# Third split-precision pair tile in the layer-0 sum, with the partial-sum tiles moved into the layer-0 filter buffer

A Trainium2 kernel in raw Bass, reviewed for correctness before it was run.

## The reference

~~~python
import numpy as np
import jax
import jax.numpy as jnp
def _softmax(x, axis=-1):
    return jax.nn.softmax(x, axis=axis)
def _gelu(x):
    return jax.nn.gelu(x, approximate=True)
def _silu(x):
    return jax.nn.silu(x)
def _sigmoid(x):
    return jax.nn.sigmoid(x)
def _layernorm(x, axis=-1, eps=1e-05):
    m = jnp.mean(x, axis=axis, keepdims=True)
    v = jnp.var(x, axis=axis, keepdims=True)
    return (x - m) / jnp.sqrt(v + eps)
def _scatter_add(tgt, idx, src, axis=0):
    return tgt.at[idx].add(src)
def _segment_sum(src, seg, n):
    return jax.ops.segment_sum(src, seg, n)
kernel_name = 'mk_dlrm_tower_d1_rec_r8_8ad175'
def setup_inputs(seed: int=0):
    np.random.seed(seed)
    _w = jnp.asarray
    def _rec_inputs():
        import jax
        import jax.numpy as jnp
        _tk = jax.random.key(seed)
        dense_ctx = jax.random.normal(jax.random.fold_in(_tk, 190), (1024, 16), jnp.float32)
        ids = jnp.stack([jax.random.randint(jax.random.fold_in(_tk, 200 + f), (1024,), 0, v, jnp.int32) for f, v in enumerate([12500, 125000, 125000, 1250, 1250, 1250, 1250, 1250, 12500, 125000, 12500, 12500, 1250, 1000, 1250, 12500, 12500, 125000, 125000, 125000, 1000, 1000, 125000, 1250, 125000, 1000, 12500, 125000, 125000, 125000, 125000, 1250, 1250, 1250, 1000, 1250, 1250, 125000, 125000])], axis=1)
        tbl_0 = 0.05 * jax.random.normal(jax.random.fold_in(_tk, 500 + 0), (12500, 16), jnp.float32)
        tbl_1 = 0.05 * jax.random.normal(jax.random.fold_in(_tk, 500 + 1), (125000, 16), jnp.float32)
        tbl_2 = 0.05 * jax.random.normal(jax.random.fold_in(_tk, 500 + 2), (125000, 16), jnp.float32)
        tbl_3 = 0.05 * jax.random.normal(jax.random.fold_in(_tk, 500 + 3), (1250, 16), jnp.float32)
        tbl_4 = 0.05 * jax.random.normal(jax.random.fold_in(_tk, 500 + 4), (1250, 16), jnp.float32)
        tbl_5 = 0.05 * jax.random.normal(jax.random.fold_in(_tk, 500 + 5), (1250, 16), jnp.float32)
        tbl_6 = 0.05 * jax.random.normal(jax.random.fold_in(_tk, 500 + 6), (1250, 16), jnp.float32)
        tbl_7 = 0.05 * jax.random.normal(jax.random.fold_in(_tk, 500 + 7), (1250, 16), jnp.float32)
        tbl_8 = 0.05 * jax.random.normal(jax.random.fold_in(_tk, 500 + 8), (12500, 16), jnp.float32)
        tbl_9 = 0.05 * jax.random.normal(jax.random.fold_in(_tk, 500 + 9), (125000, 16), jnp.float32)
        tbl_10 = 0.05 * jax.random.normal(jax.random.fold_in(_tk, 500 + 10), (12500, 16), jnp.float32)
        tbl_11 = 0.05 * jax.random.normal(jax.random.fold_in(_tk, 500 + 11), (12500, 16), jnp.float32)
        tbl_12 = 0.05 * jax.random.normal(jax.random.fold_in(_tk, 500 + 12), (1250, 16), jnp.float32)
        tbl_13 = 0.05 * jax.random.normal(jax.random.fold_in(_tk, 500 + 13), (1000, 16), jnp.float32)
        tbl_14 = 0.05 * jax.random.normal(jax.random.fold_in(_tk, 500 + 14), (1250, 16), jnp.float32)
        tbl_15 = 0.05 * jax.random.normal(jax.random.fold_in(_tk, 500 + 15), (12500, 16), jnp.float32)
        tbl_16 = 0.05 * jax.random.normal(jax.random.fold_in(_tk, 500 + 16), (12500, 16), jnp.float32)
        tbl_17 = 0.05 * jax.random.normal(jax.random.fold_in(_tk, 500 + 17), (125000, 16), jnp.float32)
        tbl_18 = 0.05 * jax.random.normal(jax.random.fold_in(_tk, 500 + 18), (125000, 16), jnp.float32)
        tbl_19 = 0.05 * jax.random.normal(jax.random.fold_in(_tk, 500 + 19), (125000, 16), jnp.float32)
        tbl_20 = 0.05 * jax.random.normal(jax.random.fold_in(_tk, 500 + 20), (1000, 16), jnp.float32)
        tbl_21 = 0.05 * jax.random.normal(jax.random.fold_in(_tk, 500 + 21), (1000, 16), jnp.float32)
        tbl_22 = 0.05 * jax.random.normal(jax.random.fold_in(_tk, 500 + 22), (125000, 16), jnp.float32)
        tbl_23 = 0.05 * jax.random.normal(jax.random.fold_in(_tk, 500 + 23), (1250, 16), jnp.float32)
        tbl_24 = 0.05 * jax.random.normal(jax.random.fold_in(_tk, 500 + 24), (125000, 16), jnp.float32)
        tbl_25 = 0.05 * jax.random.normal(jax.random.fold_in(_tk, 500 + 25), (1000, 16), jnp.float32)
        tbl_26 = 0.05 * jax.random.normal(jax.random.fold_in(_tk, 500 + 26), (12500, 16), jnp.float32)
        tbl_27 = 0.05 * jax.random.normal(jax.random.fold_in(_tk, 500 + 27), (125000, 16), jnp.float32)
        tbl_28 = 0.05 * jax.random.normal(jax.random.fold_in(_tk, 500 + 28), (125000, 16), jnp.float32)
        tbl_29 = 0.05 * jax.random.normal(jax.random.fold_in(_tk, 500 + 29), (125000, 16), jnp.float32)
        tbl_30 = 0.05 * jax.random.normal(jax.random.fold_in(_tk, 500 + 30), (125000, 16), jnp.float32)
        tbl_31 = 0.05 * jax.random.normal(jax.random.fold_in(_tk, 500 + 31), (1250, 16), jnp.float32)
        tbl_32 = 0.05 * jax.random.normal(jax.random.fold_in(_tk, 500 + 32), (1250, 16), jnp.float32)
        tbl_33 = 0.05 * jax.random.normal(jax.random.fold_in(_tk, 500 + 33), (1250, 16), jnp.float32)
        tbl_34 = 0.05 * jax.random.normal(jax.random.fold_in(_tk, 500 + 34), (1000, 16), jnp.float32)
        tbl_35 = 0.05 * jax.random.normal(jax.random.fold_in(_tk, 500 + 35), (1250, 16), jnp.float32)
        tbl_36 = 0.05 * jax.random.normal(jax.random.fold_in(_tk, 500 + 36), (1250, 16), jnp.float32)
        tbl_37 = 0.05 * jax.random.normal(jax.random.fold_in(_tk, 500 + 37), (125000, 16), jnp.float32)
        tbl_38 = 0.05 * jax.random.normal(jax.random.fold_in(_tk, 500 + 38), (125000, 16), jnp.float32)
        _rk = jax.random.fold_in(_tk, 7)
        W_top1 = 0.05 * jax.random.normal(jax.random.fold_in(_tk, 801), (400, 512), jnp.float32)
        W_top2 = 0.0441942 * jax.random.normal(jax.random.fold_in(_tk, 802), (512, 256), jnp.float32)
        W_top3 = 0.0625 * jax.random.normal(jax.random.fold_in(_tk, 803), (256, 1), jnp.float32)
        b_top1 = jnp.zeros((512,), jnp.float32)
        b_top2 = jnp.zeros((256,), jnp.float32)
        return (dense_ctx, ids, tbl_0, tbl_1, tbl_2, tbl_3, tbl_4, tbl_5, tbl_6, tbl_7, tbl_8, tbl_9, tbl_10, tbl_11, tbl_12, tbl_13, tbl_14, tbl_15, tbl_16, tbl_17, tbl_18, tbl_19, tbl_20, tbl_21, tbl_22, tbl_23, tbl_24, tbl_25, tbl_26, tbl_27, tbl_28, tbl_29, tbl_30, tbl_31, tbl_32, tbl_33, tbl_34, tbl_35, tbl_36, tbl_37, tbl_38, W_top1, b_top1, W_top2, b_top2, W_top3)
    dense_ctx, ids, tbl_0, tbl_1, tbl_2, tbl_3, tbl_4, tbl_5, tbl_6, tbl_7, tbl_8, tbl_9, tbl_10, tbl_11, tbl_12, tbl_13, tbl_14, tbl_15, tbl_16, tbl_17, tbl_18, tbl_19, tbl_20, tbl_21, tbl_22, tbl_23, tbl_24, tbl_25, tbl_26, tbl_27, tbl_28, tbl_29, tbl_30, tbl_31, tbl_32, tbl_33, tbl_34, tbl_35, tbl_36, tbl_37, tbl_38, W_top1, b_top1, W_top2, b_top2, W_top3 = _rec_inputs()
    def _L0_rec_setup():
        import jax, jax.numpy as jnp
        import numpy as np
        B, F0, D = (256, 39, 16)
        CROSS = [128, 128, 128]
        key = jax.random.key(seed)
        k0, k1, k2, k3 = jax.random.split(key, 4)
        inputs = jax.random.normal(k0, (B, F0, D), dtype=jnp.float32)
        f0 = jax.random.normal(k1, (F0 * F0, CROSS[0]), dtype=jnp.float32) * 0.05
        f1 = jax.random.normal(k2, (CROSS[0] * F0, CROSS[1]), dtype=jnp.float32) * 0.05
        f2 = jax.random.normal(k3, (CROSS[1] * F0, CROSS[2]), dtype=jnp.float32) * 0.05
        return {'inputs': inputs, 'f0': f0, 'f1': f1, 'f2': f2}
    _L0_rec_all = _L0_rec_setup()
    _L0_rec_in = {k: v for k, v in _L0_rec_all.items() if k in ('f0', 'f1', 'f2')}
    del _L0_rec_all
    return {'dense_ctx': dense_ctx, 'ids': ids, 'tbl_0': tbl_0, 'tbl_1': tbl_1, 'tbl_2': tbl_2, 'tbl_3': tbl_3, 'tbl_4': tbl_4, 'tbl_5': tbl_5, 'tbl_6': tbl_6, 'tbl_7': tbl_7, 'tbl_8': tbl_8, 'tbl_9': tbl_9, 'tbl_10': tbl_10, 'tbl_11': tbl_11, 'tbl_12': tbl_12, 'tbl_13': tbl_13, 'tbl_14': tbl_14, 'tbl_15': tbl_15, 'tbl_16': tbl_16, 'tbl_17': tbl_17, 'tbl_18': tbl_18, 'tbl_19': tbl_19, 'tbl_20': tbl_20, 'tbl_21': tbl_21, 'tbl_22': tbl_22, 'tbl_23': tbl_23, 'tbl_24': tbl_24, 'tbl_25': tbl_25, 'tbl_26': tbl_26, 'tbl_27': tbl_27, 'tbl_28': tbl_28, 'tbl_29': tbl_29, 'tbl_30': tbl_30, 'tbl_31': tbl_31, 'tbl_32': tbl_32, 'tbl_33': tbl_33, 'tbl_34': tbl_34, 'tbl_35': tbl_35, 'tbl_36': tbl_36, 'tbl_37': tbl_37, 'tbl_38': tbl_38, 'W_top1': W_top1, 'b_top1': b_top1, 'W_top2': W_top2, 'b_top2': b_top2, 'W_top3': W_top3, 'L0_rec_f0': _L0_rec_in['f0'], 'L0_rec_f1': _L0_rec_in['f1'], 'L0_rec_f2': _L0_rec_in['f2']}
def reference(dense_ctx, ids, tbl_0, tbl_1, tbl_2, tbl_3, tbl_4, tbl_5, tbl_6, tbl_7, tbl_8, tbl_9, tbl_10, tbl_11, tbl_12, tbl_13, tbl_14, tbl_15, tbl_16, tbl_17, tbl_18, tbl_19, tbl_20, tbl_21, tbl_22, tbl_23, tbl_24, tbl_25, tbl_26, tbl_27, tbl_28, tbl_29, tbl_30, tbl_31, tbl_32, tbl_33, tbl_34, tbl_35, tbl_36, tbl_37, tbl_38, W_top1, b_top1, W_top2, b_top2, W_top3, L0_rec_f0, L0_rec_f1, L0_rec_f2):
    import jax
    import jax.numpy as jnp
    def _L0_rec_ref(inputs, f0, f1, f2):
        import jax, jax.numpy as jnp
        import numpy as np
        B, F0, D = (256, 39, 16)
        CROSS = [128, 128, 128]
        filters = [f0, f1, f2]
        x0 = inputs
        xk = inputs
        outs = []
        for W in filters:
            b, f, d = x0.shape
            g = xk.shape[1]
            z = jnp.einsum('bfd,bgd->bfgd', x0, xk).reshape(b, f * g, d)
            cur = jnp.einsum('bpd,pm->bmd', z, W)
            outs.append(cur)
            xk = cur
        result = jnp.concatenate(outs, axis=1)
        return jnp.sum(result, axis=-1)
    e = jnp.stack([tbl_0[ids[:, 0]], tbl_1[ids[:, 1]], tbl_2[ids[:, 2]], tbl_3[ids[:, 3]], tbl_4[ids[:, 4]], tbl_5[ids[:, 5]], tbl_6[ids[:, 6]], tbl_7[ids[:, 7]], tbl_8[ids[:, 8]], tbl_9[ids[:, 9]], tbl_10[ids[:, 10]], tbl_11[ids[:, 11]], tbl_12[ids[:, 12]], tbl_13[ids[:, 13]], tbl_14[ids[:, 14]], tbl_15[ids[:, 15]], tbl_16[ids[:, 16]], tbl_17[ids[:, 17]], tbl_18[ids[:, 18]], tbl_19[ids[:, 19]], tbl_20[ids[:, 20]], tbl_21[ids[:, 21]], tbl_22[ids[:, 22]], tbl_23[ids[:, 23]], tbl_24[ids[:, 24]], tbl_25[ids[:, 25]], tbl_26[ids[:, 26]], tbl_27[ids[:, 27]], tbl_28[ids[:, 28]], tbl_29[ids[:, 29]], tbl_30[ids[:, 30]], tbl_31[ids[:, 31]], tbl_32[ids[:, 32]], tbl_33[ids[:, 33]], tbl_34[ids[:, 34]], tbl_35[ids[:, 35]], tbl_36[ids[:, 36]], tbl_37[ids[:, 37]], tbl_38[ids[:, 38]]], axis=1)
    z = _L0_rec_ref(e, L0_rec_f0, L0_rec_f1, L0_rec_f2)
    z = z.reshape(z.shape[0], -1)
    h = jnp.concatenate([z, dense_ctx], axis=1)
    h = jnp.maximum(h @ W_top1 + b_top1, 0.0)
    h = jnp.maximum(h @ W_top2 + b_top2, 0.0)
    y = h @ W_top3
    return y
_drawn_inputs = setup_inputs
def setup_inputs(seed=0):
    import zlib
    import numpy as np
    out = dict(_drawn_inputs(seed))
    spreads = {'b_top1': (0.0, 0.538), 'b_top2': (0.0, 0.1)}
    factors = {'tbl_0': 4.306,
     'tbl_1': 4.823,
     'tbl_2': 4.381,
     'tbl_3': 4.716,
     'tbl_4': 4.804,
     'tbl_5': 4.871,
     'tbl_6': 4.808,
     'tbl_7': 4.661,
     'tbl_8': 4.846,
     'tbl_9': 4.362,
     'tbl_10': 5.03,
     'tbl_11': 4.677,
     'tbl_12': 4.305,
     'tbl_13': 4.265,
     'tbl_14': 4.706,
     'tbl_15': 4.722,
     'tbl_16': 5.013,
     'tbl_17': 4.629,
     'tbl_18': 5.098,
     'tbl_19': 5.06,
     'tbl_20': 5.049,
     'tbl_21': 4.778,
     'tbl_22': 4.655,
     'tbl_23': 4.808,
     'tbl_24': 4.325,
     'tbl_25': 4.446,
     'tbl_26': 4.833,
     'tbl_27': 4.941,
     'tbl_28': 4.747,
     'tbl_29': 4.831,
     'tbl_30': 4.837,
     'tbl_31': 4.334,
     'tbl_32': 4.696,
     'tbl_33': 4.876,
     'tbl_34': 4.776,
     'tbl_35': 4.48,
     'tbl_36': 4.864,
     'tbl_37': 4.775,
     'tbl_38': 4.77,
     'L0_rec_f1': 4.963,
     'L0_rec_f2': 8.0}
    for name, (base, spread) in spreads.items():
        noise = np.random.default_rng([zlib.crc32(name.encode()), seed]).standard_normal(out[name].shape)
        drawn = base * np.exp(spread * noise) if base else spread * noise
        out[name] = jnp.asarray(drawn.astype(out[name].dtype))
    for name, factor in factors.items():
        out[name] = (out[name] * factor).astype(out[name].dtype)
    return out
~~~

## The kernel before

This version passed the check below.

Parts that the change does not touch are left out, as marked.

~~~python
from contextlib import ExitStack
import concourse.bass as bass
from concourse import mybir
F32 = mybir.dt.float32
F32R = mybir.dt.float32r
I32 = mybir.dt.int32
ALU = mybir.AluOpType
ACT = mybir.ActivationFunctionType
AX = mybir.AxisListType
P = 128
B, NF, D = 1024, 39, 16
M = 128
BT = B // P
QG = 4
GB = P // QG
GN = GB * D
JT = GN // P
TB = P // D
TPB = QG * JT
NG = QG * BT
NT = TPB * BT
FC = NF + 1
SHIFTS = NF // 2 + 1
BLK = P // NF
KT = SHIFTS // BLK
FAR = BLK * KT
K0 = KT + 1
SEL = BLK * NF
ROW_PARTS = [(0, NF), (NF, NF), (2 * NF, NF), (SEL, P - SEL)]
EXTRA = P - SEL
FAR_TILES, FAR_FIELD = 4, NF - FAR
ROWS = [P - k if k < FAR_TILES else SEL for k in range(KT)]
FIRST_ROWS = [SEL] * KT + [2 * NF]
SPLIT = (1, 3)
COPIES = [2 if k in SPLIT else 1 for k in range(KT)]
LEFT_FIELD, LEFT_PARTNER, LEFT_RUNS = EXTRA, EXTRA + FAR, 4
LEFT_N = FAR_FIELD - LEFT_FIELD
LEFT_PAIRS = LEFT_RUNS * LEFT_N
LEFT = 3 * LEFT_PAIRS
LEFT_COPIES = 2 * LEFT_RUNS + 4
RING = 3
PART_RING = 2
PARTED = (0, 1)
NP = len(PARTED)
def ring_uses():
    uses = [(0, k) for k in range(K0)] + [(g, k) for g in range(1, NG) for k in range(KT)]
    return {u: n for n, u in enumerate(uses)}, [K0 * g + k for g, k in uses]
CH = 10
CH_F = [range(4 * c, min(4 * c + 4, NF)) for c in range(CH)]
BANKS = 6
FUSED = (1, 3, 6, 9)
SCALED = tuple(c for c in range(CH) if c not in FUSED)
NSC = len(SCALED)
HALF = 4 * (NSC // 2)
FIRST_SUM, SUM_A = HALF, HALF + 1
PLACE = {c: 4 * i + (3 if i >= NSC // 2 else 0) for i, c in enumerate(SCALED)}
PLACES = 4 * NSC + 3
FUSE = {1: 1, 3: 5, 6: 9, 9: 14}
R0, R1 = 13, 17
NST = 17
SLOTS = JT * CH
AT_SUM = [14] + [13 + 3 * k for k in range(1, K0)]
AT_MLP2 = 5
AT_X = (5, 15, 19, 23)
AT_LEFT_HIGH = 24
AT_PAIR_HIGH = (2, 4)
LOWS = ("low 0", "low 1")
POOL_STEPS = (("low 0", 2, "low 1", 3), (4, 5), ("left", "low"), ())
RT = 4
RB = TB // RT
AT_G, AT_LAST_G = CH + 2, SLOTS - 2
CUR1_RING = JT + 1
AT_SCALARS = SLOTS - 1
L2_PARTS = 3
L2_CUTS = (0, D, 28, NF)
L2_SLICES = 4
EARLY = 16
FIRST_EARLY = 4
AHEAD = 10
LAST_FIELDS, WARM_PRODUCTS = 5, 22
PART = 10
SMALL = (range(3, 6), range(6, 8), range(12, 15), range(20, 22), range(23, 26, 2), range(31, 34), range(34, 37))
SMALL_FIELDS = [f for fs in SMALL for f in fs]
NS = len(SMALL)
PLACE_OF = {f: n for n, f in enumerate(SMALL_FIELDS)}
LARGE = [f for f in range(NF) if f not in SMALL_FIELDS]
LARGE_EARLY = [f for f in LARGE if f < NF - LAST_FIELDS]
LARGE_LAST = [f for f in LARGE if f >= NF - LAST_FIELDS]
ROUND = 1.5 * 2 ** 23
def g_tiles(n):
    if n < NG - 1:
        return range(JT * n, JT * (n + 1))
    return range(NT - JT, NT - 1) if n == NG - 1 else range(NT - 1, NT)
def small_bank_uses():
    uses = [("scalars", 0), ("scalars", 1)]
    for g in range(NG):
# ... lines 97 to 104 left out
    uses += [("G", NG - 1), ("G", NG)]
    return {u: n for n, u in enumerate(uses)}
def sum_bank_uses():
    uses = [("sum", 0)]
# ... lines 109 to 119 left out
    uses += [("G", NG - 1), ("G", NG), ("l2", BT - 1, 0)]
    return {u: n for n, u in enumerate(uses)}
def bank_uses():
    uses = []
# ... lines 124 to 134 left out
RING_USE, READ_BY = ring_uses()
BANK_USES = bank_uses()
BANK = {u: n % BANKS for n, u in enumerate(BANK_USES)}
BANK_PREVIOUS = {u: BANK_USES[n - BANKS] for n, u in enumerate(BANK_USES) if n >= BANKS}
S_USE = small_bank_uses()
C_USE = sum_bank_uses()
X_BEFORE = {u: sum(v[0] == "x" and S_USE[v] < n for v in S_USE) for u, n in S_USE.items()}
S_BEFORE = {u: n - X_BEFORE[u] for u, n in S_USE.items()}
# ... lines 143 to 151 left out
def build(nc, dense, ids, tables, w1, b1, w2, b2, w3, f0, f1, f2, out):
    ctx = ExitStack()
    with ctx:
        def sb(name, shape, dt=F32):
            return ctx.enter_context(nc.sbuf_tensor(name, shape, dt))
        def ps(name, cols=512):
            return ctx.enter_context(nc.psum_tensor(name, [P, cols], F32))
        def sem(name):
            return ctx.enter_context(nc.semaphore(name))
        f1_high = sb("f1_high", [P, NF, M], F32R)
        f1_low = sb("f1_low", [P, NF, M], F32R)
        f2_sb = sb("f2_sb", [P, NF, M])
        f0_sum = sb("f0_sum", [P, K0, M])
        f0_left = sb("f0_left", [LEFT, M], F32R)
        w1_sb = sb("w1_sb", [P, 3, 512])
        w1_dense = sb("w1_dense", [P, 512])
        w2_sb = sb("w2_sb", [P, 4, 256])
        w3_sb = sb("w3_sb", [P, 2])
        b1_sb = sb("b1_sb", [P, 4])
        b2_sb = sb("b2_sb", [P, 2])
        ident = sb("ident", [P, P])
        block = sb("block", [P, TB])
        half_block = sb("half_block", [P, RB])
        warm_mark = sb("warm_mark", [1, 2])
        ids_sb = sb("ids_sb", [P, BT, NF], I32)
        rows = sb("rows", [P, NF * D])
        x_seq = sb("x_seq", [P, 2, P, D])
        base = sb("base", [P, 2, GN])
        base_left, left_pairs = sb("base_left", [LEFT, GN]), sb("left_pairs", [LEFT, GN])
        shifted = sb("shifted", [P, KT - 1, GN])
        pairs = sb("pairs", [P, RING, GN])
        pairs_high = sb("pairs_high", [P, PART_RING, GN], F32R)
        pairs_low = sb("pairs_low", [P, PART_RING, GN], F32R)
        f0_high, f0_low = sb("f0_high", [P, NP, M], F32R), sb("f0_low", [P, NP, M], F32R)
        cur0_high = sb("cur0_high", [P, 2, GN], F32R)
        cur0_low = sb("cur0_low", [P, 2, GN], F32R)
        x_col = sb("x_col", [P, QG, JT, FC])
        sum_a, sum_b = sb("sum_a", [P, M]), sb("sum_b", [P, M])
        scaled_x = sb("scaled_x", [P, M, PLACES])
        cur1 = sb("cur1", [P, CUR1_RING, M])
        numbers = cur1[:].rearrange("p i m -> p (i m)")
        id_value, id_row, id_part = (numbers[:, 40 * i:40 * i + NF] for i in range(3))
        id_scaled, id_rounded = (numbers[:, 40 * i:40 * i + NF] for i in (3, 4))
        part_index, row_index = numbers[:, 200:200 + PART], numbers[:, 210:211]
        id_mask = numbers[:, 220:220 + NF * PART].rearrange("p (f c) -> p f c", c=PART)
        small_tables = scaled_x[:].rearrange("p m c -> p (m c)")[:, 0:len(SMALL_FIELDS) * PART * D]\
            .rearrange("p (f e) -> p f e", e=PART * D)
        one_hot = shifted[:].rearrange("p k n -> p (k n)")[:, 0:6 * P].rearrange("p (i n) -> p i n", i=2)
        masked = pairs[:, 0:2, 0:3 * PART * D]
        x_block = sb("x_block", [P, 2, JT, RB * FC])
        G = sb("G", [P, 2 * FC * P])
        f1_raw = G[:, 0:NF * M]
        f0_mirror = G[:, FC * P:FC * P + K0 * M].rearrange("p (k m) -> p k m", m=M)
        dense_sb = G[:, FC * P + K0 * M:FC * P + K0 * M + BT * D].rearrange("p (t c) -> p t c", t=BT)
        left_f0 = G[0:LEFT, FC * P + (K0 + 1) * M:FC * P + (K0 + 3) * M].rearrange("p (i m) -> p i m", m=M)
        z0 = sb("z0", [P, 3 * P])
        z_dense = sb("z_dense", [P, B])
        h1 = sb("h1", [P, 4, P])
        h2 = sb("h2", [P, 2, P])
        y = h1[0:1, 0, :]
        z2 = h2[:, 0, :]
        y_col = block[:, 0:BT - 1]
        Y = ps("Y", BANKS * 512)
        S = ps("S")
        C = ps("C")
        first_ids_in, ids_in, indices_made = sem("first_ids_in"), sem("ids_in"), sem("indices_made")
# ... lines 218 to 230 left out
        based = [sem("based_even"), sem("based_odd")]
        copied = [sem(f"copied{k}") for k in range(1, KT)]
        pool_copied = sem("pool_copied")
        left_f0_in, left_f0_ready = sem("left_f0_in"), sem("left_f0_ready")
        left_copied, left_made, left_high_ready = sem("left_copied"), sem("left_made"), sem("left_high_ready")
        left_low_ready = sem("left_low_ready")
        pair_high_ready, pair_low_ready, f0_parted = sem("pair_high_ready"), sem("pair_low_ready"), sem("f0_parted")
        first_pairs, pairs_ready = sem("first_pairs"), sem("pairs_ready")
        cur0_summed, cur0_high_ready, cur0_ready = sem("cur0_summed"), sem("cur0_high_ready"), sem("cur0_ready")
        c_read = sem("c_read")
        y_filled, scaled, acc_steps = sem("y_filled"), sem("scaled"), sem("acc_steps")
# ... lines 242 to 251 left out
        EXT = NF + KT - 1
        f0_ext = nc.dram_tensor("f0_ext", (EXT, EXT, M), F32).ap()
        FAR_RUNS = []
        for j, (u, v) in enumerate(((0, FAR), (NF - KT, FAR + 1 - KT))):
            row = 0
            while row < NF:
# ... lines 258 to 268 left out
        def load_f0(eng):
            for j in range(BLK):
                for lo, hi in ((0, KT * j), (KT * j, NF)):
                    if lo == hi:
                        continue
                    n, u = hi - lo, (lo - KT * j) % NF
                    k0 = 0 if j else 1
                    rows_j = slice(NF * j + lo, NF * j + hi)
                    eng.dma_start(f0_sum[rows_j, 0:KT, :], f0_rows(u, lo, n, [M, KT])).then_inc(f0_in, 16)
                    eng.dma_start(f0_mirror[rows_j, k0:KT, :],
                                  f0_rows(lo + k0, u, n, [EXT * M, KT - k0])).then_inc(f0_in, 16)
            eng.dma_start(f0_sum[SEL:P, 0:FAR_TILES, :],
                          f0_rows(FAR_FIELD, 0, EXTRA, [M, FAR_TILES])).then_inc(f0_in, 16)
            eng.dma_start(f0_mirror[SEL:P, 0:FAR_TILES, :],
                          f0_rows(0, FAR_FIELD, EXTRA, [EXT * M, FAR_TILES])).then_inc(f0_in, 16)
            for row, n, u, v in FAR_RUNS:
                eng.dma_start(f0_sum[row:row + n, KT, :], f0_rows(u, v, n)).then_inc(f0_in, 16)
                eng.dma_start(f0_mirror[row:row + n, KT, :], f0_rows(v, u, n)).then_inc(f0_in, 16)
        def load_left_f0(eng):
            for j in range(3):
# ... lines 289 to 299 left out
                else:
                    yield f, 0, n
        def load_small(eng, i):
            for f, r, n in small_parts(i):
                eng.dma_start(small_tables[r:r + n, PLACE_OF[f], :],
                              tables[f].rearrange("(a c) d -> a (c d)", c=PART)[r:r + n, :]).then_inc(small_in[i], 16)
        def every(fs):
            return slice(fs[0], fs[-1] + 1, fs.step)
        def spread_bank(i):
            return Y[:, 512 * (i % 2):512 * (i % 2) + P * len(SMALL[i])]
        def small_bank(i):
            return (Y[:, 2 * 512:3 * 512], Y[:, 3 * 512:4 * 512], S[:], C[:])[i % 4][:, 0:PART * D * len(SMALL[i])]
        def y_bank(use):
            return Y[:, 512 * BANK[use]:512 * (BANK[use] + 1)]
        def bank(t, c):
            return y_bank(("chunk", t, c))
        def g_bank(n, r):
            if r < 2:
                return (S, C)[r][:]
            return y_bank(("G", n, r)) if n < NG else bank(NT - 1, CH - 4 + r)
        def part_slot(g, i):
            return (NP * (g - 1) + i) % PART_RING
        def high_free(g, i):
            last = i - PART_RING
            return K0 * g + PARTED[last] + 1 if last >= 0 else K0 * (g - 1) + PARTED[last] + 1
        def low_free(g, i):
            if i >= PART_RING:
                return K0 * g + PARTED[i - PART_RING] + 1
            return K0 * g if part_slot(g, i) == part_slot(g - 1, 0) else K0 * (g - 1) + PARTED[i - PART_RING] + 1
        def left_x(g):
            return pairs_low[0:LEFT, part_slot(g, 0), :]
        def x_cols(bt, q):
            return x_seq[:, bt % 2, :, :].rearrange("p b d -> p (b d)")[:, GN * q:GN * (q + 1)]
        def g_half(bt):
            return G[:, (bt % 2) * (FC * P):(bt % 2 + 1) * (FC * P)].rearrange("p (f b) -> p f b", b=P)
        late = y_bank(("G", NG - 1, 3))
        def tail_bank(m):
            return (y_bank(("G", NG - 1, 2)), bank(NT - 1, 6), bank(NT - 1, 7), late)[m][:, 0:P]
        by_dim = rows[:].rearrange("p (f d) -> p d f", d=D)
        def rows_seq(bt):
            f = D if bt == 0 else 0
            return g_half(bt if bt else 1)[:, f:f + D, :]
        def row_part(lo, n, f=0, bt=0):
            return rows_seq(bt)[:, :, lo + f:lo + n], by_dim[:, :, f:n]
        FIRST_STEPS = len(ROW_PARTS) + 3
        def base_copy(eng, g, j):
            off = -KT * j % NF
            eng.dma_start(base[j * NF:(j + 1) * NF, g % 2, :], x_cols(*divmod(g, QG))[off:off + NF, :])\
               .then_inc(based[g % 2], 16)
        POOL_COPY, POOL_COPIES = KT - 1, 3
        def shift_copy(eng, g, k):
            done = pool_copied if g == 0 and k == POOL_COPY else copied[k - 1]
            cols = x_cols(*divmod(g, QG))
            r = FIRST_ROWS[k] if g == 0 or k in SPLIT else ROWS[k]
            eng.dma_start(shifted[0:r, k - 1, :], cols[k:k + r, :]).then_inc(done, 16)
            if g and k in SPLIT:
                eng.dma_start(shifted[r:ROWS[k], k - 1, :], cols[k + r:k + ROWS[k], :]).then_inc(done, 16)
        def far_copies(eng):
            cols = x_cols(0, 0)
            for j, v in enumerate((FAR, FAR + 1 - KT)):
                eng.dma_start(left_pairs[NF * j:NF * (j + 1), :], cols[v:v + NF, :]).then_inc(pool_copied, 16)
        blk = ctx.enter_context(nc.Block())
        @blk.sync
        def _(sp):
# ... lines 364 to 376 left out
            for g in range(1, NG):
# ... lines 378 to 383 left out
                if g >= 3:
                    sp.wait_ge(pairs_ready, KT * (g - 2))
                else:
                    sp.wait_ge(first_pairs, K0)
                for j in range(BLK):
                    base_copy(sp, g, j)
                sp.dma_start(base[SEL:P, g % 2, :], cols[FAR_FIELD:FAR_FIELD + EXTRA, :]).then_inc(based[g % 2], 16)
                for k in range(1, KT):
                    if g >= 2:
                        sp.wait_ge(pairs_ready, KT * (g - 2) + k + 1)
                    shift_copy(sp, g, k)
                if g >= 2:
# ... lines 396 to 425 left out
        def _(pool):
# ... lines 427 to 464 left out
            def pair(g, k):
                z = RING_USE[g, k]
                r = ROWS[k]
                read = READ_BY[z - RING]
                if read // K0 and read % K0 in PARTED:
                    pool.wait_ge(pair_low_ready, NP * (read // K0 - 1) + PARTED.index(read % K0) + 1)
                else:
                    pool.wait_ge(cur0_summed, read + 1)
                if k == 0:
                    pool.wait_ge(based[g % 2], 16 * (BLK + 1) * (g // 2 + 1) - (0 if g % 2 else 16))
# ... lines 475 to 480 left out
            def pair_low(g, i):
                k = PARTED[i]
                r = ROWS[k]
                pool.wait_ge(pair_high_ready, NP * (g - 1) + i + 1)
                if g >= 2 or i >= PART_RING:
                    pool.wait_ge(cur0_summed, low_free(g, i))
                pool.tensor_tensor(pairs_low[0:r, part_slot(g, i), :], pairs[0:r, RING_USE[g, k] % RING, :],
                                   pairs_high[0:r, part_slot(g, i), :].bitcast(F32),
                                   ALU.subtract).then_inc(pair_low_ready, 1)
            def left_products(g):
                pool.wait_ge(left_copied, 16 * LEFT_COPIES * g)
                pool.tensor_tensor(left_pairs[:], left_pairs[:], base_left[:], ALU.mult).then_inc(left_made, 1)
            def left_low(g):
                n = LEFT_PAIRS
                pool.wait_ge(left_high_ready, g)
                pool.tensor_tensor(left_x(g)[0:n, :], left_pairs[0:n, :], left_x(g)[0:n, :].bitcast(F32), ALU.subtract)\
                    .then_inc(left_low_ready, 1)
            pool.wait_ge(first_ids_in, 16)
            gather(0, LARGE_EARLY)
            pool.memset(warm_mark[:], 0.0).then_inc(warm, 1)
            gather(0, LARGE_LAST)
            pool.wait_ge(first_rows, FIRST_STEPS)
            pool.wait_ge(ids_in, 16)
            gather(1, range(FIRST_EARLY))
            pool.wait_ge(first_read, 4)
            shift_copy(pool, 0, POOL_COPY)
            far_copies(pool)
            gather(1, range(FIRST_EARLY, EARLY))
            pool.wait_ge(ones_set, 1)
            pool.wait_ge(half_ready, 1)
            spread(0)
            for g in range(NG):
                bt, q = divmod(g, QG)
                for j in range(JT):
                    t = JT * g + j
                    now = gathers_in_tile(t)
                    fs = list(now[1]) if now else []
                    if now and now[0] > 1 and now[1][0] == 0:
                        pool.wait_ge(rows_taken, len(ROW_PARTS) * (now[0] - 1))
                    if t == 0:
                        for k in PARTED:
                            pair(1, k)
                    ks = POOL_STEPS[j] if g + 1 < NG else ()
                    for i in range(max(len(ks), len(fs))):
                        if i < len(ks):
                            if ks[i] in LOWS:
                                pair_low(g + 1, LOWS.index(ks[i]))
                            elif ks[i] == "left":
                                left_products(g + 1)
                            elif ks[i] == "low":
                                left_low(g + 1)
                            else:
                                pair(g + 1, ks[i])
                        if i < len(fs):
                            gather(now[0], fs[i:i + 1])
                    if q == 1 and j >= 2 and bt + 1 < BT:
                        for part in ((0, 1), (2, 3))[j - 2]:
                            take_rows(bt + 1, part)
                    if j == JT - 1 and g + 2 < NG:
                        for k in PARTED:
                            pair(g + 2, k)
                    if j == JT - 1 and g + 1 < NG:
                        spread(g + 1)
        @blk.scalar
        def _(act):
            for i in range(1, NS, 2):
                load_small(act, i)
            for i in range(1, NS, 2):
                act.wait_ge(small_in[i], 16 * len(list(small_parts(i))))
            lo = 0
            for i, hi in enumerate(f1_cuts):
                act.dma_start(f1_raw[:, lo * M:hi * M].rearrange("p (f m) -> p f m", m=M),
                              f1.rearrange("(f g) m -> g f m", g=M)[:, lo:hi, :]).then_inc(f1_in[i], 16)
                lo = hi
            act.dma_start(dense_sb, dense.rearrange("(t p) c -> p t c", p=P)).then_inc(dense_in, 16)
            def f1_rounded(i):
                lo, hi = (0, *f1_cuts)[i], f1_cuts[i]
                act.wait_ge(f1_in[i], 16)
                act.activation(f1_high[:, lo:hi, :].rearrange("p f m -> p (f m)"), f1_raw[:, lo * M:hi * M],
                               ACT.Copy).then_inc(f1_high_ready, 1)
            def read_dense():
                act.wait_ge(dense_zero, 1)
                for h in range(2):
                    act.wait_ge(dense_filled, h + 1)
                    act.activation(z_dense[0:D, h * 512:(h + 1) * 512], Y[0:D, (4 + h) * 512:(5 + h) * 512],
                                   ACT.Copy).then_inc(dense_read, 1)
            f1_rounded(0)
            f1_rounded(1)
# ... lines 569 to 575 left out
                act.wait_ge(first_filled, i + 1)
                act.activation(x_seq[:, 0, 0:GB, 4 * i:4 * i + 4],
                               Y[:, 512 * i:512 * (i + 1)].rearrange("p (d b) -> p b d", d=4)[:, 0:GB, :],
                               ACT.Copy).then_inc(first_read, 1)
            act.wait_ge(first_read, 4)
            base_copy(act, 0, 2)
            for k in (1, 3):
                shift_copy(act, 0, k)
            for i in range(4):
                act.activation(x_seq[:, 0, GB:P, 4 * i:4 * i + 4],
                               Y[:, 512 * i:512 * (i + 1)].rearrange("p (d b) -> p b d", d=4)[:, GB:P, :],
                               ACT.Copy).then_inc(rest_read, 1)
            f1_rounded(2)
            read_dense()
            def read_transposes(bt, i):
                act.wait_ge(s_filled, S_USE["x", bt, i] + 1)
                act.activation(x_seq[:, bt % 2, :, 4 * i:4 * i + 4],
                               S[:].rearrange("p (d b) -> p b d", d=4), ACT.Copy).then_inc(x_read, 1)
            def read_scalars(g):
                act.wait_ge(s_filled, S_USE["scalars", g] + 1)
                act.activation(x_col[:, g % QG, :, 0:NF],
                               S[:, 0:JT * 2 * NF].rearrange("p (j f) -> p j f", j=JT)[:, :, 0:NF],
                               ACT.Copy).then_inc(s_read, 1)
            def split_cur0(g):
                act.wait_ge(cur0_summed, K0 * (g + 1))
                act.activation(cur0_high[:, g % 2, :], C[:], ACT.Copy).then_inc(cur0_high_ready, 1)
            def left_high(g):
                act.wait_ge(left_made, g)
                act.wait_ge(cur0_summed, K0 * g + PARTED[-1] + 1)
                act.activation(left_x(g), left_pairs[:], ACT.Copy).then_inc(left_high_ready, 1)
            def pair_high(g, i):
                k = PARTED[i]
                r = ROWS[k]
                act.wait_ge(pairs_ready, KT * (g - 1) + k + 1)
                if g >= 2 or i >= PART_RING:
                    act.wait_ge(cur0_summed, high_free(g, i))
                act.activation(pairs_high[0:r, part_slot(g, i), :], pairs[0:r, RING_USE[g, k] % RING, :], ACT.Copy)\
                   .then_inc(pair_high_ready, 1)
            def read_g(n, r):
                tiles = g_tiles(n)
                b0, nj = TB * (tiles[0] % TPB), len(tiles)
                to = g_half(tiles[0] // TPB)[:, :, b0:b0 + TB * nj].rearrange("p f (j r i) -> p r j i f", r=RT, i=RB)
                return act.activation(to[:, r, :, :, :],
                                      g_bank(n, r)[:, 0:nj * RB * FC].rearrange("p (j i f) -> p j i f", i=RB, f=FC),
                                      ACT.Copy)
            def read_g_banks(n):
                act.wait_ge(s_filled, S_USE["G", n] + 1)
                read_g(n, 1).then_inc(c_read, 1)
                read_g(n, 0).then_inc(s_read, 1)
                read_g(n, 2).then_inc(g_read, 1)
                read_g(n, 3).then_inc(g_read, 1)
            def scale_chunk(t, c):
                act.wait_ge(y_filled, CH * t + c + 1)
                if t and c in (SCALED[0], SCALED[NSC // 2]):
                    act.wait_ge(acc_steps, NST * (t - 1) + (R0 if c == SCALED[0] else R1))
                where = bank(t, c)
                for i, f in enumerate(CH_F[c]):
                    ins = act.activation(scaled_x[:, :, PLACE[c] + i], where[:, i * M:(i + 1) * M], ACT.Copy,
                                         scale=x_col[:, t // JT % QG, t % JT, f:f + 1])
# ... lines 635 to 651 left out
            for g in range(NG):
# ... lines 653 to 656 left out
                for j in range(JT):
                    t = JT * g + j
                    with_mlp = mlp is not None and j == 0
                    for c in range(CH):
# ... lines 661 to 669 left out
                        if CH * j + c in AT_X and q == 2 and bt + 1 < BT:
                            read_transposes(bt + 1, AT_X.index(CH * j + c))
                        if CH * j + c in AT_PAIR_HIGH and g + 1 < NG:
                            pair_high(g + 1, AT_PAIR_HIGH.index(CH * j + c))
                        if CH * j + c == AT_LEFT_HIGH and g + 1 < NG:
                            left_high(g + 1)
# ... lines 676 to 700 left out
        def _(dve):
# ... lines 702 to 711 left out
            dve.wait_ge(id_steps, 3)
            dve.tensor_scalar(id_row, id_rounded, ROUND, None, ALU.subtract).then_inc(id_steps, 1)
            dve.wait_ge(id_steps, 4)
            dve.scalar_tensor_tensor(id_part, id_row, -float(PART), id_value, ALU.mult, ALU.add).then_inc(id_steps, 1)
# ... lines 716 to 747 left out
            def sum_f0():
                dve.wait_ge(f0_in, 16 * F0_LOADS)
                dve.wait_ge(mirror_zero, 1)
                for r, k, end in ((P, 0, FAR_TILES), (SEL, FAR_TILES, KT), (2 * NF, KT, K0)):
                    dve.tensor_tensor(f0_sum[0:r, k:end, :], f0_sum[0:r, k:end, :], f0_mirror[0:r, k:end, :],
                                      ALU.add).then_inc(f0_ready, 1)
            def split_f1(i):
                lo, hi = (0, *f1_cuts)[i], f1_cuts[i]
                dve.wait_ge(f1_high_ready, i + 1)
                dve.tensor_tensor(f1_low[:, lo:hi, :].rearrange("p f m -> p (f m)"), f1_raw[:, lo * M:hi * M],
                                  f1_high[:, lo:hi, :].rearrange("p f m -> p (f m)").bitcast(F32),
                                  ALU.subtract).then_inc(f1_ready, 1)
            early = NF - LAST_FIELDS
            dve.wait_ge(small_rows, NS)
# ... lines 762 to 773 left out
            split_f1(0)
            for k in range(K0):
                r = FIRST_ROWS[k]
                if k >= RING:
                    dve.wait_ge(cur0_summed, k - RING + 1)
                if k == 0:
                    dve.wait_ge(first_read, 4)
                    dve.wait_ge(based[0], 16 * BLK)
                    shift = x_cols(0, 0)[0:r, :]
                else:
                    if k >= POOL_COPY:
                        dve.wait_ge(pool_copied, 16 * POOL_COPIES)
                    else:
                        dve.wait_ge(copied[k - 1], 16)
                    shift = shifted[0:r, k - 1, :] if k < KT else left_pairs[0:r, :]
                dve.tensor_tensor(pairs[0:r, k % RING, :], shift, base[0:r, 0, :], ALU.mult).then_inc(first_pairs, 1)
            split_f1(1)
            def split_cur0(g):
                dve.wait_ge(cur0_high_ready, g + 1)
                dve.tensor_tensor(cur0_low[:, g % 2, :], C[:], cur0_high[:, g % 2, :].bitcast(F32),
                                  ALU.subtract).then_inc(cur0_ready, 1)
                dve.tensor_reduce(z0[:, GB * g % (3 * P):GB * g % (3 * P) + GB],
                                  C[:].rearrange("p (b d) -> p b d", d=D), AX.X, ALU.add).then_inc(c_read, 1)
# ... lines 797 to 804 left out
            def fuse(t, c):
                q, j = t // JT % QG, t % JT
                dve.wait_ge(y_filled, CH * t + c + 1)
                for i, f in enumerate(CH_F[c]):
                    acc = (sum_a, sum_b)[i % 2][:]
                    src = bank(t, c)[:, i * M:(i + 1) * M]
                    x = x_col[:, q, j, f:f + 1]
# ... lines 812 to 824 left out
                fuse(t, FUSED[0])
                fuse(t, FUSED[1])
                if j == 0 and q and g >= QG:
                    layer2_read(g // QG - 1, q - 1)
                if j == JT - 1 and g + 1 < NG:
                    split_cur0(g + 1)
                fuse(t, FUSED[2])
                dve.wait_ge(scaled, NSC * t + NSC // 2)
                dve.tensor_reduce(scaled_x[:, :, FIRST_SUM], scaled_x[:, :, 0:HALF],
                                  AX.X, ALU.add).then_inc(acc_steps, 1)
                fuse(t, FUSED[3])
                dve.wait_ge(scaled, NSC * t + NSC)
                dve.wait_ge(acc_steps, n0 + R1 - 1)
                if t >= CUR1_RING:
                    dve.wait_ge(s_filled, S_USE["G", (t - CUR1_RING) // JT] + 1)
                dve.tensor_reduce(cur1[:, t % CUR1_RING, :], scaled_x[:, :, FIRST_SUM:PLACES],
                                  AX.X, ALU.add).then_inc(acc_steps, 1)
            split_cur0(0)
            split_f1(2)
            dve.wait_ge(left_f0_in, 16 * 6 * LEFT_RUNS)
            dve.tensor_tensor(left_f0[:, 0, :], left_f0[:, 0, :], left_f0[:, 1, :], ALU.add).then_inc(left_f0_ready, 1)
            dve.wait_ge(left_f0_ready, 1)
            dve.tensor_copy(f0_left[:], left_f0[:, 0, :]).then_inc(left_f0_ready, 1)
            dve.wait_ge(left_f0_ready, 2)
            dve.tensor_tensor(f0_left[64:LEFT, :], left_f0[64:LEFT, 0, :], f0_left[64:LEFT, :].bitcast(F32),
                              ALU.subtract).then_inc(left_f0_ready, 1)
            dve.wait_ge(left_f0_ready, 3)
            dve.tensor_copy(f0_left[64:2 * LEFT_PAIRS, :], left_f0[64:2 * LEFT_PAIRS, 0, :]).then_inc(left_f0_ready, 1)
            dve.tensor_copy(f0_high[:], f0_sum[:, 0:NP, :]).then_inc(f0_parted, 1)
            dve.wait_ge(f0_parted, 1)
            dve.tensor_tensor(f0_low[:], f0_sum[:, 0:NP, :], f0_high[:].bitcast(F32),
                              ALU.subtract).then_inc(f0_parted, 1)
            for g in range(NG):
                for j in range(JT):
                    tile(JT * g + j, g, g % QG, j)
            dve.wait_ge(s_filled, S_USE["G", NG] + 1)
            b0 = TB * (TPB - 1)
            last_b = g_half(BT - 1)[:, :, b0:b0 + TB].rearrange("p f (r i) -> p r i f", i=RB)
            for r in (1, 3):
                dve.tensor_copy(last_b[:, r, :, :], g_bank(NG, r)[:, 0:RB * FC].rearrange("p (i f) -> p i f", f=FC))\
                   .then_inc(c_read if r == 1 else g_read, 1)
            dve.wait_ge(l2_filled, L2_PARTS * (BT - 1) + 1)
            dve.tensor_copy(z2, C[:, 0:P]).then_inc(c_read, 1)
        @blk.tensor
        def _(pe):
            pe.wait_ge(consts_made, 3)
            for i in range(NS + 1):
                if i < NS:
                    if i == 0:
                        pe.wait_ge(id_steps, 4)
                    if i >= 2:
                        pe.wait_ge(hot_made, i - 1)
                    for n, f in enumerate(SMALL[i]):
                        ins = pe.matmul(spread_bank(i)[:, n * P:(n + 1) * P], id_row[:, f:f + 1].broadcast_to([P, P]),
                                        ident[:], start=True, stop=True)
                    ins.then_inc(ids_spread, 1)
                if i:
                    pe.wait_ge(hot_made, i)
                    pe.wait_ge(small_in[i - 1], 16 * len(list(small_parts(i - 1))))
                    if i > 4:
                        pe.wait_ge(small_masked, i - 4)
                    for n, f in enumerate(SMALL[i - 1]):
                        a = tables[f].shape[0] // PART
                        ins = pe.matmul(small_bank(i - 1)[:, n * PART * D:(n + 1) * PART * D],
# ... lines 889 to 907 left out
                elif g < QG:
                    pe.wait_ge(rest_read, 4)
                else:
                    pe.wait_ge(x_read, JT * bt)
                for j in range(JT):
                    ins = pe.transpose(S[:, j * 2 * NF:(j + 1) * 2 * NF],
                                       x_cols(bt, q)[0:2 * NF, j * P:(j + 1) * P], ident[0:2 * NF, 0:2 * NF])
                ins.then_inc(s_filled, 1)
            def cur0_sum(g, k):
                if k == 0 and g:
                    pe.wait_ge(c_read, C_USE["sum", g])
                if g and k == KT:
                    pe.wait_ge(left_low_ready, g)
                    if g == 1:
                        pe.wait_ge(left_f0_ready, 4)
                    w, x = f0_left[:], left_x(g)
                else:
                    if g:
                        pe.wait_ge(pairs_ready, KT * (g - 1) + k + 1)
                        r = ROWS[k]
                    else:
                        pe.wait_ge(first_pairs, k + 1)
                        r = FIRST_ROWS[k]
                    w, x = f0_sum[0:r, k, :], pairs[0:r, RING_USE[g, k] % RING, :]
                if g and k in PARTED:
                    i = PARTED.index(k)
                    pe.wait_ge(pair_low_ready, NP * (g - 1) + i + 1)
                    if g == 1:
                        pe.wait_ge(f0_parted, 2)
                    high, low = pairs_high[0:r, part_slot(g, i), :], pairs_low[0:r, part_slot(g, i), :]
                    pe.matmul(C[:], f0_high[0:r, i, :], high, start=k == 0, stop=False)
                    pe.matmul(C[:], f0_low[0:r, i, :], high, start=False, stop=False)
                    pe.matmul(C[:], f0_high[0:r, i, :], low, start=False, stop=False).then_inc(cur0_summed, 1)
                else:
                    pe.matmul(C[:], w, x, start=k == 0, stop=k == K0 - 1).then_inc(cur0_summed, 1)
            def bank_free(use):
                previous = BANK_PREVIOUS.get(use)
                if previous and previous[0] == "G":
                    _, n, r = previous
                    pe.wait_ge(g_read, 2 * n + r - 1)
                elif previous:
                    _, t, c = previous
                    if c in FUSED:
                        pe.wait_ge(acc_steps, NST * t + FUSE[c] + len(CH_F[c]) - 1)
                    else:
                        pe.wait_ge(scaled, NSC * t + SCALED.index(c) + 1)
            def g_products(n):
                s_free(("G", n))
                pe.wait_ge(c_read, C_USE["G", n])
                if n < NG:
                    bank_free(("G", n, 2))
                    bank_free(("G", n, 3))
                tiles = g_tiles(n)
                pe.wait_ge(acc_steps, NST * (tiles[-1] + 1))
                pe.wait_ge(block_made, tiles[0] // JT + 1)
                for i, t in enumerate(tiles):
                    for r in (1, 2, 3, 0):
                        b = slice(r * RB * D, (r + 1) * RB * D)
# ... lines 966 to 1021 left out
            pe.wait_ge(f0_ready, 3)
            for k in range(K0):
                cur0_sum(0, k)
            scalars(1)
# ... lines 1026 to 1115 left out
_INS = (["dense_ctx", "ids"] + [f"tbl_{i}" for i in range(39)]
        + ["W_top1", "b_top1", "W_top2", "b_top2", "W_top3", "L0_rec_f0", "L0_rec_f1", "L0_rec_f2"])
def kernel(**inputs):
# ... lines 1119 to 1124 left out
    for name in _INS:
        a = _np.ascontiguousarray(inputs[name])
        arrays[f"in_{name}_dram"] = a
        args[name] = nc.dram_tensor(f"in_{name}_dram", a.shape, _mybir.dt.from_np(a.dtype), kind="ExternalInput").ap()
    out = nc.dram_tensor("out_0_dram", (B, 1), _mybir.dt.float32, kind="ExternalOutput").ap()
# ... lines 1130 to 1135 left out
~~~

## The change

The change adds pair tile 4 to the tiles that the layer-0 sum multiplies as float32r high and low parts in three passes, instead of one fp32 matmul. The two-slot rings for the parts keep their size, so the free rules, the slot that holds the left-over pairs, and the ACT and Pool schedules are adjusted to three parts per group. Only tiles 0 and 1 are still built a group ahead. The larger `f0_high` and `f0_low` are paid for by placing `sum_a` and `sum_b` in the slices of `f0_sum` that are dead after group 0.

~~~diff
--- before.py
+++ after.py
@@ -39,10 +39,11 @@
 LEFT = 3 * LEFT_PAIRS
 LEFT_COPIES = 2 * LEFT_RUNS + 4
 RING = 3
 PART_RING = 2
-PARTED = (0, 1)
+PARTED = (0, 1, 4)
 NP = len(PARTED)
+AHEAD_PAIRS = PARTED[:2]
 def ring_uses():
     uses = [(0, k) for k in range(K0)] + [(g, k) for g in range(1, NG) for k in range(KT)]
     return {u: n for n, u in enumerate(uses)}, [K0 * g + k for g, k in uses]
 CH = 10
@@ -62,11 +63,11 @@
 AT_SUM = [14] + [13 + 3 * k for k in range(1, K0)]
 AT_MLP2 = 5
 AT_X = (5, 15, 19, 23)
 AT_LEFT_HIGH = 24
-AT_PAIR_HIGH = (2, 4)
-LOWS = ("low 0", "low 1")
-POOL_STEPS = (("low 0", 2, "low 1", 3), (4, 5), ("left", "low"), ())
+AT_PAIR_HIGH = (2, 4, 17)
+LOWS = ("low 0", "low 1", "low 4")
+POOL_STEPS = (("low 0", 2, "low 1", 3), (4, 5), ("left", "low 4", "low"), ())
 RT = 4
 RB = TB // RT
 AT_G, AT_LAST_G = CH + 2, SLOTS - 2
 CUR1_RING = JT + 1
@@ -185,9 +186,9 @@
         f0_high, f0_low = sb("f0_high", [P, NP, M], F32R), sb("f0_low", [P, NP, M], F32R)
         cur0_high = sb("cur0_high", [P, 2, GN], F32R)
         cur0_low = sb("cur0_low", [P, 2, GN], F32R)
         x_col = sb("x_col", [P, QG, JT, FC])
-        sum_a, sum_b = sb("sum_a", [P, M]), sb("sum_b", [P, M])
+        sum_a, sum_b = f0_sum[:, 0, :], f0_sum[:, KT, :]
         scaled_x = sb("scaled_x", [P, M, PLACES])
         cur1 = sb("cur1", [P, CUR1_RING, M])
         numbers = cur1[:].rearrange("p i m -> p (i m)")
         id_value, id_row, id_part = (numbers[:, 40 * i:40 * i + NF] for i in range(3))
@@ -324,11 +325,11 @@
             return K0 * g + PARTED[last] + 1 if last >= 0 else K0 * (g - 1) + PARTED[last] + 1
         def low_free(g, i):
             if i >= PART_RING:
                 return K0 * g + PARTED[i - PART_RING] + 1
-            return K0 * g if part_slot(g, i) == part_slot(g - 1, 0) else K0 * (g - 1) + PARTED[i - PART_RING] + 1
+            return K0 * g if part_slot(g, i) == part_slot(g - 1, 1) else K0 * (g - 1) + PARTED[i - PART_RING] + 1
         def left_x(g):
-            return pairs_low[0:LEFT, part_slot(g, 0), :]
+            return pairs_low[0:LEFT, part_slot(g, 1), :]
         def x_cols(bt, q):
             return x_seq[:, bt % 2, :, :].rearrange("p b d -> p (b d)")[:, GN * q:GN * (q + 1)]
         def g_half(bt):
             return G[:, (bt % 2) * (FC * P):(bt % 2 + 1) * (FC * P)].rearrange("p (f b) -> p f b", b=P)
@@ -517,9 +518,9 @@
                     fs = list(now[1]) if now else []
                     if now and now[0] > 1 and now[1][0] == 0:
                         pool.wait_ge(rows_taken, len(ROW_PARTS) * (now[0] - 1))
                     if t == 0:
-                        for k in PARTED:
+                        for k in AHEAD_PAIRS:
                             pair(1, k)
                     ks = POOL_STEPS[j] if g + 1 < NG else ()
                     for i in range(max(len(ks), len(fs))):
                         if i < len(ks):
@@ -536,9 +537,9 @@
                     if q == 1 and j >= 2 and bt + 1 < BT:
                         for part in ((0, 1), (2, 3))[j - 2]:
                             take_rows(bt + 1, part)
                     if j == JT - 1 and g + 2 < NG:
-                        for k in PARTED:
+                        for k in AHEAD_PAIRS:
                             pair(g + 2, k)
                     if j == JT - 1 and g + 1 < NG:
                         spread(g + 1)
         @blk.scalar
@@ -600,9 +601,9 @@
                 act.wait_ge(cur0_summed, K0 * (g + 1))
                 act.activation(cur0_high[:, g % 2, :], C[:], ACT.Copy).then_inc(cur0_high_ready, 1)
             def left_high(g):
                 act.wait_ge(left_made, g)
-                act.wait_ge(cur0_summed, K0 * g + PARTED[-1] + 1)
+                act.wait_ge(cur0_summed, K0 * g + PARTED[1] + 1)
                 act.activation(left_x(g), left_pairs[:], ACT.Copy).then_inc(left_high_ready, 1)
             def pair_high(g, i):
                 k = PARTED[i]
                 r = ROWS[k]
@@ -849,12 +850,14 @@
             dve.tensor_tensor(f0_left[64:LEFT, :], left_f0[64:LEFT, 0, :], f0_left[64:LEFT, :].bitcast(F32),
                               ALU.subtract).then_inc(left_f0_ready, 1)
             dve.wait_ge(left_f0_ready, 3)
             dve.tensor_copy(f0_left[64:2 * LEFT_PAIRS, :], left_f0[64:2 * LEFT_PAIRS, 0, :]).then_inc(left_f0_ready, 1)
-            dve.tensor_copy(f0_high[:], f0_sum[:, 0:NP, :]).then_inc(f0_parted, 1)
-            dve.wait_ge(f0_parted, 1)
-            dve.tensor_tensor(f0_low[:], f0_sum[:, 0:NP, :], f0_high[:].bitcast(F32),
-                              ALU.subtract).then_inc(f0_parted, 1)
+            for i, k in enumerate(PARTED):
+                dve.tensor_copy(f0_high[:, i, :], f0_sum[:, k, :]).then_inc(f0_parted, 1)
+            dve.wait_ge(f0_parted, NP)
+            for i, k in enumerate(PARTED):
+                dve.tensor_tensor(f0_low[:, i, :], f0_sum[:, k, :], f0_high[:, i, :].bitcast(F32),
+                                  ALU.subtract).then_inc(f0_parted, 1)
             for g in range(NG):
                 for j in range(JT):
                     tile(JT * g + j, g, g % QG, j)
             dve.wait_ge(s_filled, S_USE["G", NG] + 1)
@@ -932,9 +935,9 @@
                 if g and k in PARTED:
                     i = PARTED.index(k)
                     pe.wait_ge(pair_low_ready, NP * (g - 1) + i + 1)
                     if g == 1:
-                        pe.wait_ge(f0_parted, 2)
+                        pe.wait_ge(f0_parted, 2 * NP)
                     high, low = pairs_high[0:r, part_slot(g, i), :], pairs_low[0:r, part_slot(g, i), :]
                     pe.matmul(C[:], f0_high[0:r, i, :], high, start=k == 0, stop=False)
                     pe.matmul(C[:], f0_low[0:r, i, :], high, start=False, stop=False)
                     pe.matmul(C[:], f0_high[0:r, i, :], low, start=False, stop=False).then_inc(cur0_summed, 1)
~~~

## The check

The check is the build for the chip, then a run in the instruction-level simulator with its race detector on. The run must end, and the outputs must be finite and agree with the reference within bounds. The ways it can end:

A. it passes
B. a data race: two accesses to the same memory (SBUF, PSUM or DRAM) that nothing orders, a PSUM bank conflict among them
C. a semaphore race: a wait that different increments can meet, or an increment or clear that is not ordered with a wait and can change what the wait sees
D. deadlock or hang: instructions wait on each other for ever, whether the build finds the cycle, the simulator stops, or the run times out
E. NaN or inf turns up in an output or on the way
F. wrong values: finite, but they differ from the reference by more than the check allows
G. a read of memory that was never written or still holds another tile's data, or an access out of bounds
H. the build refuses the kernel: no space, an operand or instruction that the hardware rules do not allow, or a check of the builder such as low-precision accumulation
I. the chip stops the program with an error

## The review, before the run

Constants used: K0=7, KT=6, NP=3, SEL=117, FAR_TILES=4, ROWS=[128,127,126,125,117,117].

**Part rings.** Part n=3(g-1)+i uses slot n%2.
- `high_free`: i=0 gives 7(g-1)+2, the read of (g-1,1). i=1 gives 7(g-1)+5, the read of (g-1, tile 4). i=2 gives 7g+1, the read of (g,0). Each is the part two places back.
- `low_free`: `left_x(g)` now sits in the slot of (g,1), which (g+1,0) reuses. i=0 gives 7g, the left-over matmul of g-1. i=1 gives 7(g-1)+5 and i=2 gives 7g+1. All are right.
- `left_high` waits for 7g+2, after PE has read (g,1). Low part 4 is in the other slot. Safe.

**Pair ring.** For g>=1 tile k uses slot (1+k)%3. `pair(g,1)` reuses the slot of (g-1,4). That tile is now parted, so the wait becomes `pair_low_ready` >= 3(g-1), which is "low 4" of g-1. Pool issues it earlier. Increment order 0, 1, 4 agrees on ACT and Pool, and `pairs_ready` still rises in k order.

**Deadlock.**
- ACT slot 17 needs pair 4 and PE's k=0 (slot 14).
- Pool's pair 5 needs PE's k=2 (slot 19).
- "low 4" follows pair 5 and "left", and needs ACT slot 17.
- PE needs "low 4" at slot 25.
- ACT slot 24 needs `left_made`, and the final "low" follows it.

No cycle. `AT_PAIR_HIGH` slot 17 is c=7, inside the ordinary loop.

**f0_parted.** Three copies and three subtractions make 6. DVE waits for 3 and PE for `2 * NP`. Right.

**sum_a / sum_b in f0_sum.** PE reads `f0_sum[:, 0, :]` and `f0_sum[:, KT, :]` only in group 0. `split_cur0(0)` on DVE waits for `cur0_high_ready`, which ACT raises after `cur0_summed` reaches 7. So PE has finished before the first `fuse`. From g=1, k=0 uses `f0_high` and `f0_low`, and k=6 uses `f0_left`. The `f0_low` read of slice 0 comes before the first write of `sum_a` on the same in-order engine, with no semaphore wait between. That is a read before a write, so a small race risk remains.

**Space.** Two more 512-byte slices per partition replace two 512-byte tensors. Net zero.

**Uninitialised rows: the least trusted place.** The old copy read `f0_sum[:, 0:NP, :]` with NP=2. Slices 0 and 1 have all 128 partitions loaded. The new loop runs `dve.tensor_copy(f0_high[:, i, :], f0_sum[:, k, :])` with k=4, again over all 128 partitions.

`load_f0` fills `f0_sum[rows_j, 0:KT, :]` for three blocks of 39, so partitions 0..116. Partitions 117..127 come only from `f0_sum[SEL:P, 0:FAR_TILES, :]`, slices 0..3. The FAR runs fill slice KT alone. `sum_f0` respects this by using `(SEL, FAR_TILES, KT)`, 117 rows, for slices 4 and 5.

No shown line writes `f0_sum[117:128, 4, :]`, and the new `sum_a` and `sum_b` cover slices 0 and 6. The copy therefore reads 11 partitions × 128 never-written values. The subtraction into `f0_low[:, 2, :]` reads them again and also reads the NaN just copied.

PE takes only `f0_high[0:r, i, :]` with r=117, so the garbage never reaches the output. The result would be numerically right. But the simulator holds NaN there, and a check on what an instruction reads or produces stops at this copy, before tile 0. Only a write of those rows of `f0_sum` in an omitted line, such as a memset or a load, would close this, and the earlier code had no need of one.

**Numerics.** Three passes high·high, low·high, high·low match tiles 0 and 1. The start and stop flags for k=4 are both False. Fine.

Chances: A 0.15, B 0.07, C 0.01, D 0.04, E 0.24, F 0.02, G 0.45, H 0.02, I 0.00.

Forecast: G

## The result

The version read memory that it had not written, or went out of bounds.

~~~text
RuntimeError: Attempt to read data for sbuf tensor f0_sum (id: 9) accessed memory that's partially uninitialized
~~~

## The repair

A later version passed the same check. Against the failing version:

~~~diff
--- before.py
+++ after.py
@@ -846,23 +846,25 @@
             dve.tensor_tensor(left_f0[:, 0, :], left_f0[:, 0, :], left_f0[:, 1, :], ALU.add).then_inc(left_f0_ready, 1)
             dve.wait_ge(left_f0_ready, 1)
             dve.tensor_copy(f0_left[:], left_f0[:, 0, :]).then_inc(left_f0_ready, 1)
             dve.wait_ge(left_f0_ready, 2)
             dve.tensor_tensor(f0_left[64:LEFT, :], left_f0[64:LEFT, 0, :], f0_left[64:LEFT, :].bitcast(F32),
                               ALU.subtract).then_inc(left_f0_ready, 1)
             dve.wait_ge(left_f0_ready, 3)
             dve.tensor_copy(f0_left[64:2 * LEFT_PAIRS, :], left_f0[64:2 * LEFT_PAIRS, 0, :]).then_inc(left_f0_ready, 1)
             for i, k in enumerate(PARTED):
-                dve.tensor_copy(f0_high[:, i, :], f0_sum[:, k, :]).then_inc(f0_parted, 1)
+                dve.tensor_copy(f0_high[0:ROWS[k], i, :], f0_sum[0:ROWS[k], k, :]).then_inc(f0_parted, 1)
             dve.wait_ge(f0_parted, NP)
             for i, k in enumerate(PARTED):
-                dve.tensor_tensor(f0_low[:, i, :], f0_sum[:, k, :], f0_high[:, i, :].bitcast(F32),
+                r = ROWS[k]
+                dve.tensor_tensor(f0_low[0:r, i, :], f0_sum[0:r, k, :], f0_high[0:r, i, :].bitcast(F32),
                                   ALU.subtract).then_inc(f0_parted, 1)
+            dve.wait_ge(f0_parted, 2 * NP)
             for g in range(NG):
                 for j in range(JT):
                     tile(JT * g + j, g, g % QG, j)
             dve.wait_ge(s_filled, S_USE["G", NG] + 1)
             b0 = TB * (TPB - 1)
             last_b = g_half(BT - 1)[:, :, b0:b0 + TB].rearrange("p f (r i) -> p r i f", i=RB)
             for r in (1, 3):
                 dve.tensor_copy(last_b[:, r, :, :], g_bank(NG, r)[:, 0:RB * FC].rearrange("p (i f) -> p i f", f=FC))\
                    .then_inc(c_read if r == 1 else g_read, 1)
~~~

## Why

**The fault.** `PARTED = (0, 1, 4)` makes tile 4 a parted tile. Its weights are split by `dve.tensor_copy(f0_high[:, i, :], f0_sum[:, k, :])`, over all 128 partitions for every `k`. Slice 4 of `f0_sum` has data in only 117 partitions.

**The arithmetic.**
- `BLK` is 128 // 39 = 3, `KT` is 6, and `SEL` is 3 · 39 = 117. `EXTRA` is 11 and `FAR_TILES` is 4.
- `load_f0` writes `f0_sum[rows_j, 0:KT, :]` for three blocks of 39 rows, so slices 0 to 5 are filled in partitions 0 to 116.
- Partitions 117 to 127 are filled only by `f0_sum[SEL:P, 0:FAR_TILES, :]`, which covers slices 0 to 3.
- The `FAR_RUNS` loads go to slice `KT`, which is 6.
- `sum_f0` adds in place over `(SEL, FAR_TILES, KT)` for slices 4 and 5, so it too ends at partition 116.
- The new names `sum_a` and `sum_b` lie on slices 0 and 6.

Partitions 117 to 127 of slice 4, 11 × 128 values, therefore have no writer in the lines shown.

**The order of events.** The copies for `k` = 0 and 1 read slices whose 128 partitions are all loaded. The third copy, `i` = 2 and `k` = 4, reads 117 written partitions and 11 unwritten ones. That fits "sbuf tensor f0_sum" and "partially uninitialized". The subtraction into `f0_low[:, i, :]` reads the same rows, but it comes later on the same engine, after `dve.wait_ge(f0_parted, NP)`.

The old code copied `f0_sum[:, 0:NP, :]` with `NP` = 2. It took whole partitions too, but only of slices 0 and 1, so the full-height slice was correct there.

**The repair.** Two changed instructions remove the fault:
- `dve.tensor_copy(f0_high[0:ROWS[k], i, :], f0_sum[0:ROWS[k], k, :])` reads 117 partitions for `k` = 4.
- `dve.tensor_tensor(f0_low[0:r, i, :], f0_sum[0:r, k, :], ...)` with `r = ROWS[k]` does the same. It is needed as well: it would otherwise read the unwritten rows of `f0_sum`, and now also rows of `f0_high` that the narrowed copy no longer writes.

This is a cure. `cur0_sum` takes `f0_high[0:r, i, :]` and `f0_low[0:r, i, :]` with `r = ROWS[k]`, so the split now produces exactly the rows that the matmuls read. A memset of slice 4, ordered before the loads, would also have given the read a writer (not run).

The added `dve.wait_ge(f0_parted, 2 * NP)` has nothing to do with this message. It makes DVE wait until the subtractions, one of which reads slice 0 of `f0_sum`, have finished before `tile` begins to use `sum_a` in that slice.

**What is not settled.** The message names the tensor and not the instruction; the copy is identified by the counts above. The repaired version was run only with all its changes together. Whether the race detector would have objected without the added wait is not run.

## On a chip

By the code shown, this fault would do no harm on a chip: the copy and the subtraction would put leftover SBUF contents into partitions 117 to 127 of the third part slice, and `cur0_sum` reads only `f0_high[0:r, i, :]` and `f0_low[0:r, i, :]` with `r` = 117. Only the checker objects to the read. This rests on the code as printed, and no chip run is shown. It does not cover the wait before `tile` that the repair adds.

## The review in hindsight

The review found the fault and chose the right letter. The deciding step was to compare, slice by slice, the partitions that `load_f0` writes with those that the new loop reads. That gave "11 partitions × 128 never-written values" for slice 4.

It confirmed the count from a second place, `(SEL, FAR_TILES, KT)` in `sum_f0`, which stops at 117 rows for slices 4 and 5. It also explained why the same full-height slice passed with `NP` = 2.

It rightly separated the illegal read from the result, noting that PE takes only `r` = 117 rows, which kept F low. The 0.24 on E reflected doubt over whether the simulator would stop on the read or on a NaN it produced; the message settles that for the read.

Its remark that the `f0_low` read of slice 0 and the first write of `sum_a` have "no semaphore wait between" points at the spot where the repair adds one. `fuse` does wait on `y_filled` there, but nothing in the lines shown makes that wait cover the subtractions. No run shows whether that spot alone would have failed.

## What to carry to other kernels

When a list of tile indices grows, recompute the written extent of every slice that the new index brings in; a full-height `[:, k, :]` that was right for the old indices can reach rows that the loads never fill. Compare each operand's partition range with the loads and with the consumer's range, here `ROWS[k]`, and give the intermediate steps the same bound. Here a read of unwritten rows stopped the simulator although, by the code shown, no matmul uses those rows.
